# A change to a kernel

A Trainium2 kernel in raw Bass. Each change is traced through the code before it is run; then its result is given, and at the end why.

## The inputs

The reference program's inputs, by name, type and shape:

~~~text
x: float32 [8, 128, 256]
ctx_2048: float32 [8, 128, 256]
mask_BxS2_bf1: bool [8, 128]
L0_xattn_Wq: float32 [256, 256]
L0_xattn_bq: float32 [256]
L0_xattn_Wkv: float32 [256, 512]
L0_xattn_bkv: float32 [512]
L0_xattn_Wp: float32 [256, 256]
L0_xattn_bp: float32 [256]
L0_ffn_gate_w: float32 [8, 256]
L0_ffn_gate_proj_w: float32 [8, 176, 256]
L0_ffn_up_proj_w: float32 [8, 176, 256]
L0_ffn_down_proj_w: float32 [8, 256, 176]
L0_ffn_shared_gate_proj_w: float32 [704, 256]
L0_ffn_shared_up_proj_w: float32 [704, 256]
L0_ffn_shared_down_proj_w: float32 [256, 704]
L0_ffn_shared_expert_gate_w: float32 [1, 256]
L1_ffn_gate_weight: float32 [32, 256]
L1_ffn_gate_up_proj: float32 [32, 192, 256]
L1_ffn_down_proj: float32 [32, 256, 96]
L1_ffn_similarity: float32 [32, 32]
L2_xattn_ln_w: float32 [256]
L2_xattn_ln_b: float32 [256]
L2_xattn_wq: float32 [2048, 256]
L2_xattn_wq_scale: float32 []
L2_xattn_q_in_scale: float32 [256]
L2_xattn_wqx: float32 [2048, 256]
L2_xattn_wqx_scale: float32 []
L2_xattn_qx_in_scale: float32 [256]
L2_xattn_wk: float32 [1024, 256]
L2_xattn_wk_scale: float32 []
L2_xattn_k_in_scale: float32 [256]
L2_xattn_wv: float32 [1024, 256]
L2_xattn_wv_scale: float32 []
L2_xattn_v_in_scale: float32 [256]
L2_xattn_w_kv_x: float32 [2048, 256]
L2_xattn_qln_w: float32 [128]
L2_xattn_qln_b: float32 [128]
L2_xattn_kln_w: float32 [128]
L2_xattn_kln_b: float32 [128]
L2_xattn_qxln_w: float32 [128]
L2_xattn_qxln_b: float32 [128]
L2_xattn_kxln_w: float32 [128]
L2_xattn_kxln_b: float32 [128]
L2_xattn_wproj: float32 [256, 4096]
L2_xattn_proj_w_scale: float32 []
L2_xattn_proj_in_scale: float32 []
L2_xattn_proj_smooth: float32 [4096]
L2_ffn_Wg: float32 [8, 256, 256]
L2_ffn_Wu: float32 [8, 256, 256]
L2_ffn_Wd: float32 [8, 256, 256]
L2_ffn_Wr: float32 [256, 8]
L2_ffn_temperature: float32 [1]
L3_xattn_Wq: float32 [256, 256]
L3_xattn_Wk: float32 [256, 64]
L3_xattn_Wv: float32 [256, 64]
L3_xattn_Wo: float32 [256, 256]
L3_ffn_router_weight: float32 [64, 256]
L3_ffn_gate_up_proj: float32 [64, 256, 192]
L3_ffn_down_proj: float32 [64, 96, 256]
~~~

## The kernel

This version passes the check below. Parts that the changes do not touch are left out, as marked.

~~~python
from contextlib import ExitStack
import numpy as np
import concourse.bass as bass
from concourse import mybir
F32 = mybir.dt.float32
BF16 = mybir.dt.bfloat16
I16 = mybir.dt.int16
I32 = mybir.dt.int32
U8 = mybir.dt.uint8
U32 = mybir.dt.uint32
ALU = mybir.AluOpType
ACT = mybir.ActivationFunctionType
AX = mybir.AxisListType.X
P = 128
D = 256
KD = D // P
B = 8
T = B * P
LN_EPS = 1e-5
HALF = 512
class Program:
    def __init__(self, nc, ctx, dram, out):
        self.nc, self.ctx, self.dram, self.out = nc, ctx, dram, out
        self.sems = []
    def sem(self, name):
        self.sems.append(self.nc.alloc_semaphore(name=name))
        return self.sems[-1]
    def credit(self, eng, sem, n):
        cell = self.credits[:, self.n_credits:self.n_credits + 1]
        self.n_credits += 1
        if eng is self.nc.scalar:
            eng.activation(cell, self.ident[:, 0:1], ACT.Copy).then_inc(sem, n)
        else:
            eng.memset(cell, 0.0).then_inc(sem, n)
    def sb(self, name, shape, dt=F32):
        return self.ctx.enter_context(self.nc.sbuf_tensor(name, shape, dt))
# ... lines 37 to 42 left out
    ch, rest_in = Chain(pool, pg.sem("l2_split_steps")), pg.sem("l2_rest_in")
    pool.wait_ge(pg.l2_w_in, 16 * 3)
    for half, sets in enumerate((((K_, 0, 1), (Q_, 1024, 2)), ((V_, 0, 1), (QX, 1024, 2)))):
# ... lines 46 to 48 left out
        for which, base, n in sets:
# ... lines 50 to 61 left out
    pg.sems = []
# ... lines 63 to 65 left out
    pg.x = pg.sb("x_res", [P, B, D])
    pg.xn = pg.sb("x_norm", [P, B, D])
    pg.xnT = pg.sb("x_normT", [P, KD, T])
    pg.ident = pg.sb("ident", [P, P])
    pg.identb = pg.sb("identb", [P, P], BF16)
    pg.credits, pg.n_credits = pg.sb("credits", [P, 64]), 0
    pg.ctxt = pg.sb("ctx_tok", [P, B, D])
    pg.ctxT = pg.sb("ctxT", [P, KD, T])
    x_in, id0, id1, c_in, c_tr, c_ev = (pg.sem(n) for n in ("x_in", "id_zero", "id_set", "ctx_in", "ctx_turned", "ctx_kept"))
    with ExitStack() as st:
        ps = [st.enter_context(nc.psum_tensor(f"su_ps{i}", [P, HALF], F32)) for i in range(4)]
# ... lines 77 to 106 left out
def norm(pg, name, src, to_zero=None, raw_in=None):
# ... lines 108 to 110 left out
        pg.l2_w3 = pg.sb("l2_w3", [P, 3, KD, 6144], BF16)
        pg.l2_wx = pg.sb("l2_wx", [P, KD, 2048])
        pg.l2_in_scale = pg.sb("l2_in_scale", [P, 4 * KD])
        pg.l2_raw = raw_in.enter_context(nc.sbuf_tensor("l2_raw", [P, KD, 3072], F32))
        pg.l2_w_in = pg.nc.alloc_semaphore(name="l2_w_in")
# ... lines 116 to 120 left out
        rs = st.enter_context(nc.sbuf_tensor(f"{name}_rs", [P, 3, B], F32))
        ps = [st.enter_context(nc.psum_tensor(f"{name}_ps{i}", [P, HALF], F32)) for i in range(4)]
# ... lines 123 to 174 left out
def experts(pg, name, n_chunks, slots, body, weights, scratch, tiles, segments, pool_prog=None):
    nc = pg.nc
    moving = isinstance(tiles, int)
    w_in = [pg.sem(f"{name}_w_in{j}") for j in range(slots)]
    route_in = [pg.sem(f"{name}_route_in{j}") for j in range(2)]
    gu_done, silu_done, mul_done, h_done, slot_free, added = (
        pg.sem(f"{name}_{n}") for n in ("gu_done", "silu_done", "mul_done", "h_done", "slot_free", "added"))
    def loop(eng, start, count, step):
        def one(base, i=None):
# ... lines 184 to 196 left out
        def sb(n, shape, dt=F32):
            return st.enter_context(nc.sbuf_tensor(f"{name}_{n}", shape, dt))
# ... lines 199 to 208 left out
            def rows(at, n):
                return scratch[bass.ds(at, n), :].unsqueeze(1).to_broadcast([n, P // n, T])
# ... lines 211 to 300 left out
        self.eng, self.sem, self.n, self.base = eng, sem, 0, 0
    def add(self, ins):
        self.n += 1
        ins.then_inc(self.sem, 1)
    def wait(self):
        self.eng.wait_ge(self.sem, self.base + self.n)
    def link(self, ins):
        self.add(ins)
        self.wait()
def router(pg, name, E, rows, w_key, scratch, allocate, pool_prog, act_prog, vector_prog, pe_prog=None, sp_prog=None, slots=None):
# ... lines 311 to 314 left out
    r.name, r.E, r.pg = name, E, pg
    r.w_in, r.logits, r.steps, r.route, r.turned, r.kept, r.stored, r.consts, r.act_done, r.vec_done, r.pe_done, r.const_steps, r.const_in = (
        pg.sem(f"{name}_{s}") for s in ("w_in", "logits", "steps", "route", "turned", "kept", "stored", "consts",
                                        "act_done", "vec_done", "pe_done", "const_steps", "const_in"))
    with ExitStack() as st:
        def sb(m, shape, dt=F32):
            return st.enter_context(nc.sbuf_tensor(f"{name}_{m}", shape, dt))
        def psum(m, shape, dt=F32):
            return st.enter_context(nc.psum_tensor(f"{name}_{m}", shape, dt))
        n_logits = pg.dram[w_key].shape[2]
        r.w = sb("w", [P, KD, n_logits])
        r.io = sb("iota", [P, E])
# ... lines 327 to 329 left out
        r.at = sb("at", [P, B, 8], U32)
# ... lines 331 to 407 left out
        r.one = sb("one", [P, 2, B, E])
# ... lines 409 to 420 left out
    nc, E, K, S = pg.nc, 32, 8, 4
    THRESHOLD = 0.5
    def allocate(r, sb, psum):
        r.one = sb("one", [P, B, K, E])
# ... lines 425 to 433 left out
        r.rows = [psum(f"rows{i}", [P, HALF]) for i in range(2)]
# ... lines 435 to 469 left out
        one = r.one[:].rearrange("p b k e -> p (b k) e")
# ... lines 471 to 486 left out
        top, keep, kept_w, moved_w, seen = flat
# ... lines 488 to 512 left out
        r.one = sb("one", [P, 2, B, E])
# ... lines 514 to 556 left out
def carried(eng, body):
    body(0, 0, False, True)
    with eng.Fori(0, (B - 2) // 2) as i:
        body(i * 2 + 1, 1, True, True)
        body(i * 2 + 2, 0, True, True)
    body(B - 1, 1, True, True)
    body(B, 0, True, False)
def is_last(b):
    return isinstance(b, int) and b == B - 1
def behind(step, k, b, u, old, new, count):
    if k >= 0 and new:
        step(b, u, k)
    if k < 0 and old:
        step(b - 1, 1 - u, k + count)
def attention_l1(pg):
    nc, H, C = pg.nc, 8, 16
# ... lines 573 to 575 left out
    const, masks, qm_in, cb_in, vz_in, scores, maxed, nm_turned, augmented, shifted, exped, pv, recip, scaled, added = (
        pg.sem(f"l1x_{m}") for m in sems)
    with ExitStack() as st:
        def sb(m, shape, dt=F32):
            return st.enter_context(nc.sbuf_tensor(f"l1x_{m}", shape, dt))
        def psum(m, shape, dt=F32):
            return st.enter_context(nc.psum_tensor(f"l1x_{m}", shape, dt))
# ... lines 583 to 589 left out
        nm = sb("nm", [P, 2, KD, P])
        qa = sb("qa", [P, 2, D])
        pT = sb("pT", [P, 2, 4, KD, D])
        rec = sb("rec", [P, D])
        on = sb("on", [P, 2, D])
        ring = [psum(f"r{i}", [P, 2, 2 * D]) for i in range(3)]
        nmT = psum("nmT", [P, 2 * D])
        po = psum("po", [P, 2, D])
        block = st.enter_context(nc.Block())
        split = (slice(0, 1), slice(1, B))
        uses = []
        slot_of = {}
# ... lines 602 to 607 left out
        def freed(eng, kind, q, pr):
            u = slot_of[kind, q, pr]
            if u >= 3:
                k, q0, p0 = uses[u - 3]
                eng.wait_ge(maxed if k == "s" else exped, 2 * q0 + p0 + 1)
            return ring[u % 3]
        @block.gpsimd
        def _(pool):
# ... lines 616 to 618 left out
            for par in range(2):
                for j in range(4):
                    rows = slice(32 * j, 32 * j + 32)
                    g.affine_select(out=quarter[rows, par:par + 1], in_=quarter[rows, par:par + 1],
                                    compare_op=(ALU.is_gt if par == 0 else ALU.is_ge), fill=0.0,
                                    base=(C if par == 0 else -C), pattern=[[0, 1]],
# ... lines 625 to 636 left out
            for b in range(B):
                pool.wait_ge(scaled, b + 1)
                g.tensor_tensor(pg.x[:, b, :], pg.x[:, b, :], on[:, b % 2, :], ALU.add).then_inc(added, 1)
        @block.tensor
        def _(pe):
            def score(q, pr):
                b, par = divmod(q, 2)
                ps = freed(pe, "s", q, pr)
# ... lines 645 to 647 left out
                for mh in range(2):
                    for jj in range(2):
                        rows = slice(32 * (2 * pr + jj), 32 * (2 * pr + jj) + 32)
                        last = nc.tensor.matmul(ps[:, jj, mh * D:(mh + 1) * D], qm[rows, par, b, mh * P:(mh + 1) * P], cb[rows, par, b, :],
                                                start=True, stop=True)
                last.then_inc(scores, 1)
            def turn_max(q):
                pe.wait_ge(maxed, 2 * q + 2)
                if q >= 1:
                    pe.wait_ge(augmented, q)
                for mh in range(2):
                    last = nc.tensor.transpose(nmT[:, mh * P:(mh + 1) * P], nm[:, q % 2, mh, :], pg.ident[:])
                last.then_inc(nm_turned, 1)
            def shift(q, pr):
                b, par = divmod(q, 2)
                ps = freed(pe, "t", q, pr)
                if pr == 0:
                    pe.wait_ge(augmented, q + 1)
                for nh in range(2):
                    for jj in range(2):
                        rows = slice(32 * (2 * pr + jj), 32 * (2 * pr + jj) + 32)
                        last = nc.tensor.matmul(ps[:, jj, nh * D:(nh + 1) * D], cb[rows, par, b, nh * P:(nh + 1) * P], qa[rows, par, :],
                                                start=True, stop=True)
                last.then_inc(shifted, 1)
            def value(q):
                b, par = divmod(q, 2)
                pe.wait_ge(exped, 2 * q + 2)
                if par == 0 and b >= 1:
                    pe.wait_ge(scaled, b)
                if q == 0:
                    pe.wait_ge(vz_in, 2 + 2 + 2 * KD)
                for nh in range(KD):
                    for what in range(2):
                        for j in range(4):
                            rows = slice(32 * j, 32 * j + 32)
# ... lines 683 to 685 left out
                last.then_inc(pv, 1)
# ... lines 687 to 699 left out
        def _(act):
            act.wait_ge(masks, 2)
            for half in split:
                for par in range(2):
                    nc.scalar.activation(cb[:, par, half, :], pg.ctxt[:, half, :], ACT.Identity, scale=own[:, par:par + 1],
                                         bias=other[:, par:par + 1]).then_inc(cb_in, 1)
            for q in range(Q):
                for pr in range(2):
                    act.wait_ge(shifted, 2 * q + pr + 1)
                    if q >= 2:
                        act.wait_ge(pv, q - 1)
                    ps = ring[slot_of["t", q, pr] % 3]
                    nc.scalar.activation(pT[:, q % 2, 2 * pr:2 * pr + 2].rearrange("p j k n -> p (j k n)"),
                                         ps[:].rearrange("p j n -> p (j n)"), ACT.Exp).then_inc(exped, 1)
        @block.vector
        def _(dve):
# ... lines 716 to 719 left out
            for half in split:
                for par in range(2):
                    v.tensor_scalar(qm[:, par, half, :], pg.xn[:, half, :], quarter[:, par:par + 1], None, ALU.mult).then_inc(qm_in, 1)
            def top(q, pr):
                par = q % 2
                z = C * (1 - par)
                ps = ring[slot_of["s", q, pr] % 3]
                out = nm[:, par].rearrange("p m (j r) -> p j m r", r=32)[:, 2 * pr:2 * pr + 2, :, z]
                dve.wait_ge(scores, 2 * q + pr + 1)
                v.tensor_reduce(out, ps[:].rearrange("p j (m n) -> p j m n", m=2), AX, ALU.max, negate=True).then_inc(maxed, 1)
            def augment(q):
                b, par = divmod(q, 2)
                dve.wait_ge(nm_turned, q + 1)
                if q >= 2:
                    dve.wait_ge(shifted, 2 * (q - 1))
                if q == 0:
                    dve.wait_ge(qm_in, 4)
                v.tensor_tensor(qa[:, par, :], nmT[:, 0:D], qm[:, par, b, :], ALU.add).then_inc(augmented, 1)
            def scale(b):
                dve.wait_ge(pv, 2 * b + 2)
                v.reciprocal(rec[:], po[:, 1, :]).then_inc(recip, 1)
                dve.wait_ge(recip, b + 1)
                if b >= 2:
                    dve.wait_ge(added, b - 1)
                v.tensor_tensor(on[:, b % 2, :], po[:, 0, :], rec[:], ALU.mult).then_inc(scaled, 1)
            for i in range(Q + 3):
                if i < Q:
                    top(i, 0)
                if i >= 4 and i % 2 == 0:
                    scale((i - 4) // 2)
                if 0 <= i - 1 < Q:
                    augment(i - 1)
                if i < Q:
# ... lines 753 to 953 stand in the diff
    ch.link(v.tensor_scalar(step, step, 2.0 ** -6, 256.0, ALU.max, ALU.min))
    ch.link(v.scalar_tensor_tensor(out=wide, in0=step, scalar=1.5 * 2.0 ** 20, in1=z, op0=ALU.mult, op1=ALU.add))
    return v.scalar_tensor_tensor(out=out, in0=step, scalar=-1.5 * 2.0 ** 20, in1=wide, op0=ALU.mult, op1=ALU.add)
LNW, LNB, IN_SCALE, AFFINE, SMOOTH = 0, KD, 2 * KD, 2 * KD + 4 * KD, 2 * KD + 4 * KD + 8
N_COLS = SMOOTH + 32
Q_, QX, K_, V_ = range(4)
def attention_l2(pg):
    nc, G, DH = pg.nc, 8, 128
    U = 4
    W = U * DH
    SCALE = 1.0 / np.sqrt(DH)
    norm(pg, "l2xm", pg.xn)
    outer = ExitStack()
    with outer:
        def ob(m, shape, dt=F32):
            return outer.enter_context(nc.sbuf_tensor(f"l2x_{m}", shape, dt))
        wp = ob("wp", [P, 32, D], BF16)
# ... lines 971 to 973 left out
        cols_in, lnt, inverse, divided, steps, rounded, wp_kept = (
            pg.sem(f"l2q_{m}") for m in ("cols_in", "ln_affine", "inverse", "divided", "steps", "rounded", "wp_kept"))
        wp_in = [pg.sem(f"l2q_wp_in{i}") for i in range(2)]
        with ExitStack() as st:
            def sb(m, shape, dt=F32):
                return st.enter_context(nc.sbuf_tensor(f"l2q_{m}", shape, dt))
# ... lines 980 to 986 left out
            jobs = [(k, j) for k in range(KD) for j in range(4)]
            @block.sync
            def _(sp):
                sp.dma_start(cols[:], pg.dram["l2_cols"]).then_inc(cols_in, 16)
                sp.dma_start(scales[:], pg.dram["l2_scales"].unsqueeze(0).to_broadcast([P, 6])).then_inc(cols_in, 16)
                for q in range(16):
                    if q >= 2:
                        sp.wait_ge(wp_kept, q - 1)
                    sp.dma_start(wps[:, q % 2], pg.dram["l2_wp"][:, 2 * q:2 * q + 2, :]).then_inc(wp_in[q % 2], 16)
            @block.scalar
            def _(act):
                act.wait_ge(cols_in, 32)
                for k in range(KD):
                    nc.scalar.activation(lnT[:, k, :], pg.xnT[:, k, :], ACT.Identity, scale=cols[:, LNW + k:LNW + k + 1],
                                         bias=cols[:, LNB + k:LNB + k + 1]).then_inc(lnt, 1)
                act.wait_ge(inverse, 1)
                act.wait_ge(lnt, KD)
                for n, (k, j) in enumerate(jobs):
# ... lines 1005 to 1007 left out
                    nc.scalar.activation(z[:, n % 2], lnT[:, k, :], ACT.Copy, scale=rin[:, c:c + 1]).then_inc(divided, 1)
            @block.gpsimd
            def _(pool):
                def keep(q):
                    pool.wait_ge(wp_in[q % 2], 16 * (q // 2) + 16)
                    nc.gpsimd.tensor_copy(wp[:, 2 * q:2 * q + 2, :], wps[:, q % 2]).then_inc(wp_kept, 1)
# ... lines 1014 to 1017 left out
            def _(dve):
                ch = Chain(dve, steps)
                dve.wait_ge(cols_in, 32)
                nc.vector.reciprocal(rin[:], cols[:, IN_SCALE:IN_SCALE + 4 * KD]).then_inc(inverse, 1)
# ... lines 1022 to 1031 left out
        with ExitStack() as st:
            def sb(m, shape, dt=F32):
                return st.enter_context(nc.sbuf_tensor(f"l2x_{m}", shape, dt))
            def psum(m, shape, dt=F32):
                return st.enter_context(nc.psum_tensor(f"l2x_{m}", shape, dt))
# ... lines 1037 to 1040 left out
            half = sb("half", [P, 5, U])
            mv = sb("mv", [P, 4, U, 2])
            bn = sb("bn", [P, 4, U, 6])
            rs = sb("rs", [P, 4, 3, U])
            kT = sb("kT", [P, 2, G, P])
            qT = sb("qT", [P, 2, 4, U, P])
            v = pg.xnT
            mx = sb("mx", [P, 2, U])
            sm = sb("sm", [P, 2, U])
            rsm = sb("rsm", [P, 2, U])
            p, pT = (pg.xn[:, 4 * i:4 * i + 4, :].rearrange("p (i a) (c n) -> p i (a c) n", a=2, c=2) for i in range(2))
# ... lines 1052 to 1056 left out
            pr = [psum(f"pr{i}", [P, U, DH]) for i in range(2)]
            tr = psum("tr", [P, U, P])
            s_ps = [psum(f"s{i}", [P, U, P]) for i in range(2)]
            pt = psum("pt", [P, U, P])
            o_ps = psum("o", [P, U, P])
# ... lines 1062 to 1114 left out
            def _(pe):
                def fn(pi, ai, zi):
                    for t in range(8):
                        if pi is not None and t < 8:
# ... lines 1119 to 1121 left out
                            if side == 0 or 2 <= t < 6:
                                src = xq[:, (K_, K_, Q_, Q_, Q_, Q_, V_, V_)[t] if side == 0 else QX]
# ... lines 1124 to 1245 left out
                            nc.vector.tensor_reduce(mx[:, a % 2, :], s_ps[a % 2][:], AX, ALU.max, negate=True).then_inc(s["maxed"], 1)
# ... lines 1247 to 1273 left out
def attention_l0(pg):
    nc, H, C = pg.nc, 16, 16
    R = 3 * C
    outer = ExitStack()
    with outer:
        def ob(m, shape, dt=F32):
            return outer.enter_context(nc.sbuf_tensor(f"l0x_{m}", shape, dt))
        qT = ob("qT", [R, H, T], BF16)
        kT = ob("kT", [R, H, T], BF16)
# ... lines 1283 to 1286 left out
        wo = ob("wo", [P, KD, D])
# ... lines 1288 to 1290 left out
            def sb(m, shape, dt=F32):
                return st.enter_context(nc.sbuf_tensor(f"l0p_{m}", shape, dt))
            wq = sb("wq", [P, KD, D])
            wkv = sb("wkv", [P, KD, 2 * D])
            bias = sb("bias", [P, 3, D])
# ... lines 1296 to 1413 left out
            def sb(m, shape, dt=F32):
                return st.enter_context(nc.sbuf_tensor(f"l0m_{m}", shape, dt))
            def psum(m, shape, dt=F32):
                return st.enter_context(nc.psum_tensor(f"l0m_{m}", shape, dt))
            mx = sb("mx", [P, 4])
            bias = sb("bias", [P, 4])
            pf = sb("pf", [P, 4, T])
            pi = sb("pi", [P, 4, T], BF16)
            pT = sb("pT", [P, 4, B, P], BF16)
            sm = sb("sm", [P, 2, H])
            rs = sb("rs", [P, 2, H])
            on = sb("on", [P, 2, D])
            oT = sb("oT", [P, 2, KD, P])
# ... lines 1427 to 1454 left out
                def score(n):
                    b, h = divmod(n, H)
                    if n >= 3:
                        pe.wait_ge(s["exped"], n - 2)
                    for g in range(2):
                        last = nc.tensor.matmul(s_ps[n % 3][:, g * HALF:(g + 1) * HALF], qT[:, h, b * P:(b + 1) * P],
                                                kT[:, h, g * HALF:(g + 1) * HALF], start=True, stop=True)
                    last.then_inc(s["scores"], 1)
                def value(n):
                    b, h = divmod(n, H)
                    pe.wait_ge(moved[n % 4], 16 * (n // 4) + 16)
                    if h == 0 and b >= 1:
                        pe.wait_ge(s["scaled"], b)
                    for k in range(B):
                        last = nc.tensor.matmul(o_ps[:, h * C:(h + 1) * C], pT[:, n % 4, k, :], v[:, k, h * C:(h + 1) * C],
                                                start=(k == 0), stop=(k == B - 1))
                    last.then_inc(s["pv"], 1)
                def turn_output(b):
                    pe.wait_ge(s["scaled"], b + 1)
                    if b >= 1:
                        pe.wait_ge(s["added"], b)
                    for k in range(KD):
                        last = nc.tensor.transpose(f_ps[:, k * P:(k + 1) * P], on[:, b % 2, k * P:(k + 1) * P], pg.ident[:])
                    last.then_inc(s["o_turned"], 1)
                def output(b):
                    pe.wait_ge(s["o_kept"], 2 * b + 2)
                    for k in range(KD):
                        last = nc.tensor.matmul(f_ps[:, D:2 * D], oT[:, b % 2, k, :], wo[:, k, :], start=(k == 0), stop=(k == KD - 1))
                    last.then_inc(s["out"], 1)
# ... lines 1484 to 1494 left out
                def exps(n):
                    b, h = divmod(n, H)
                    act.wait_ge(s["biased"], n + 1)
                    if n >= 4:
                        act.wait_ge(s["rounded"], n - 3)
                    if h == 0 and b >= 2:
                        act.wait_ge(s["scaled"], b - 1)
                    nc.scalar.activation(pf[:, n % 4, :], s_ps[n % 3][:], ACT.Exp, scale=sq[:, b, h:h + 1], bias=bias[:, n % 4:n % 4 + 1],
                                         accum_out=sm[:, b % 2, h:h + 1]).then_inc(s["exped"], 1)
                def keep_output(b):
                    act.wait_ge(s["o_turned"], b + 1)
                    for k in range(KD):
                        nc.scalar.activation(oT[:, b % 2, k, :], f_ps[:, k * P:(k + 1) * P], ACT.Copy, scale=sv[:, k:k + 1]).then_inc(s["o_kept"], 1)
# ... lines 1508 to 1514 left out
                def top(n):
                    dve.wait_ge(s["scores"], n + 1)
                    if n >= 4:
                        dve.wait_ge(s["biased"], n - 3)
                    nc.vector.tensor_reduce(mx[:, n % 4:n % 4 + 1], s_ps[n % 3][:], AX, ALU.max).then_inc(s["maxed"], 1)
# ... lines 1520 to 1524 left out
                def scale(b):
                    dve.wait_ge(s["exped"], H * b + H)
                    nc.vector.reciprocal(rs[:, b % 2], sm[:, b % 2]).then_inc(s["recip"], 1)
                    dve.wait_ge(s["recip"], b + 1)
                    dve.wait_ge(s["pv"], H * b + H)
                    nc.vector.tensor_tensor(on[:, b % 2, :].rearrange("p (h c) -> p h c", c=C), o_ps[:, 0:D].rearrange("p (h c) -> p h c", c=C),
                                            rs[:, b % 2].unsqueeze(2).to_broadcast([P, H, C]), ALU.mult).then_inc(s["scaled"], 1)
                def add(b):
                    dve.wait_ge(s["out"], b + 1)
                    nc.vector.tensor_tensor(pg.x[:, b, :], pg.x[:, b, :], f_ps[:, D:2 * D], ALU.add).then_inc(s["added"], 1)
# ... lines 1535 to 1543 left out
def moe_l3(pg, xw, rows):
# ... lines 1545 to 1552 left out
    w_in = [pg.sem(f"l3m_w_in{i}") for i in range(LOADS)]
    gathered = [pg.sem(f"l3m_gathered{i}") for i in range(AHEAD)]
    put = [pg.sem(f"l3m_put{i}") for i in range(NY)]
    back = [pg.sem(f"l3m_back{i}") for i in range(B)]
    with ExitStack() as st:
        def sb(m, shape, dt=F32):
            return st.enter_context(nc.sbuf_tensor(f"l3m_{m}", shape, dt))
# ... lines 1560 to 1565 left out
        mask = sb("mask", [P, B, E], BF16)
# ... lines 1567 to 1570 left out
        before = sb("before", [P, P], BF16)
# ... lines 1572 to 1592 left out
        ps = [st.enter_context(nc.psum_tensor(f"l3m_ps{i}", [P, HALF], F32)) for i in range(8)]
# ... lines 1594 to 1729 left out
        def _(dve):
# ... lines 1731 to 1734 left out
            v.tensor_tensor(ex[:], lg, small[:, 0, :].unsqueeze(2).to_broadcast(wide), ALU.subtract).then_inc(s["shifted"], 1)
# ... lines 1736 to 1766 left out
            for r in range(rounds):
                top = v.max(lst[:, 8 * r:8 * r + 8], kb[:, r % 2, :])
# ... lines 1769 to 1771 left out
            top.then_inc(s["listed"], 1)
# ... lines 1773 to 1799 left out
            for t in range(B):
                dve.wait_ge(back[t], 16)
# ... lines 1802 to 1805 left out
def program(nc, dram, out):
    with ExitStack() as ctx:
        pg = Program(nc, ctx, dram, out)
        setup(pg)
        def scratch(name, rows):
            return nc.dram_tensor(name, (rows, T), F32, kind="Internal").ap()
        l3_rows = nc.dram_tensor("l3_rows", (8 * T + 4 * P, D), F32, kind="Internal").ap()
        pg.zero_row = pg.sb("zero_row", [P, D])
        pg.rows_zeroed = nc.alloc_semaphore(name="l3_rows_zeroed")
# ... lines 1815 to 1842 left out
def halves(w):
    return w.reshape(2, 128, w.shape[1]).transpose(1, 0, 2)
def ffn_chunks(gate, up, down, group, per):
# ... lines 1846 to 1851 left out
    gu = gu.transpose(0, 4, 3, 1, 2).reshape(-1, 128, 512)
    return np.concatenate([gu, d], 2)
def layout(v):
    a = {"x": v["x"], "ctx": v["ctx_2048"]}
    a["l0_wq"], a["l0_wkv"], a["l0_wp"] = (halves(v[f"L0_xattn_{n}"]) for n in ("Wq", "Wkv", "Wp"))
    a["l0_bias"] = np.stack([v["L0_xattn_bq"], v["L0_xattn_bkv"][:256], v["L0_xattn_bp"]])
    a["l0_bv"] = v["L0_xattn_bkv"][256:].reshape(2, 128).T
    pad = np.zeros((64, 256), np.float32)
    shared = [np.concatenate([w, pad])[None] for w in
              (v["L0_ffn_shared_gate_proj_w"], v["L0_ffn_shared_up_proj_w"], v["L0_ffn_shared_down_proj_w"].T)]
    a["l0_router"] = halves(np.concatenate([v["L0_ffn_gate_w"], v["L0_ffn_shared_expert_gate_w"]]).T)
    a["l0_ffn"] = np.concatenate([
        ffn_chunks(*shared, 1, 128),
        ffn_chunks(v["L0_ffn_gate_proj_w"], v["L0_ffn_up_proj_w"], v["L0_ffn_down_proj_w"].transpose(0, 2, 1), 8, 16)])
    a["l1_router"] = halves(v["L1_ffn_gate_weight"].T)
    a["l1_sim"] = v["L1_ffn_similarity"]
    w = v["L1_ffn_gate_up_proj"]
    a["l1_ffn"] = ffn_chunks(w[:, :96], w[:, 96:], v["L1_ffn_down_proj"].transpose(0, 2, 1), 4, 32)
    a["l2_router"] = halves(v["L2_ffn_Wr"])
    a["l2_temp"] = v["L2_ffn_temperature"]
    a["l2_ffn"] = ffn_chunks(v["L2_ffn_Wg"].transpose(0, 2, 1), v["L2_ffn_Wu"].transpose(0, 2, 1), v["L2_ffn_Wd"], 8, 16)
    a["l3_router"] = halves(v["L3_ffn_router_weight"].T)
    cols = [v["L2_xattn_ln_w"].reshape(2, 128), v["L2_xattn_ln_b"].reshape(2, 128)]
    cols += [v[f"L2_xattn_{n}_in_scale"].reshape(2, 128) for n in ("q", "qx", "k", "v")]
    cols += [v[f"L2_xattn_{n}ln_{c}"][None] for n in ("q", "qx", "k", "kx") for c in "wb"]
    cols += [v["L2_xattn_proj_smooth"].reshape(32, 128)]
    a["l2_cols"] = np.concatenate(cols).T
    a["l2_scales"] = np.stack([v["L2_xattn_wq_scale"], v["L2_xattn_wqx_scale"], v["L2_xattn_wk_scale"], v["L2_xattn_wv_scale"],
                               v["L2_xattn_proj_in_scale"], v["L2_xattn_proj_w_scale"]]).reshape(6)
    kv = v["L2_xattn_w_kv_x"]
    a["l2_w"] = halves(np.concatenate([v["L2_xattn_wk"], v["L2_xattn_wq"], v["L2_xattn_wv"], v["L2_xattn_wqx"]]).T)
# ... lines 1883 to 1892 stand in the diff
    a["l3_moe"] = np.concatenate([gu, down], 2).reshape(16, 4, 128, 640).transpose(0, 2, 1, 3).reshape(16, 128, 2560)
    return a
def kernel(**inputs):
    import concourse.bacc as bacc
    from concourse.bass_utils import run_bass_kernel_spmd
    nc = bacc.Bacc("TRN2", target_bir_lowering=False, num_devices=1)
    arrays, dram = {}, {}
    for name, a in layout({k: np.asarray(v) for k, v in inputs.items()}).items():
        a = np.ascontiguousarray(a)
        arrays[f"in_{name}"] = a
        dram[name] = nc.dram_tensor(f"in_{name}", a.shape, mybir.dt.from_np(a.dtype), kind="ExternalInput").ap()
    out = nc.dram_tensor("out", (B, P, D), F32, kind="ExternalOutput").ap()
    program(nc, dram, out)
    r = run_bass_kernel_spmd(nc, [arrays], core_ids=[0])
    return r.results[0]["out"]
~~~

## The check

Each version is built for the chip and then run in the instruction-level simulator with its race detector on. The run must end, and the outputs must be finite and agree with the reference within bounds. A version can fail by a data race, a semaphore race, a deadlock, NaN or inf, wrong values, a read of memory that it has not written, or a refusal by the build. The simulator fills memory that was never written with NaN and refuses most reads of bytes that still belong to an earlier tile.

## Change 1, to the kernel above

~~~diff
--- before.py
+++ after.py
@@ -753,201 +753,258 @@
                     top(i, 1)
 def attention_l3(pg):
     nc, G, J, C = pg.nc, 4, 4, 16
-    FMAX = float(np.finfo(np.float32).max)
-    names = ("w_in", "mask_in", "mask_step", "limits", "rel", "slopes", "proj", "proj_kept", "v_done", "v_kept", "scores", "biased", "steps", "maxed",
-             "exped", "p_turned", "p_kept", "pv", "scaled", "o_turned", "o_kept", "out", "added", "recips")
+    POS, HERE, MASKED, MAXIMUM = C, C + 1, C + 2, C + 3
+    FAR = -1e37
+    names = ("w_in", "mask_in", "places", "slopes", "zeroed", "ones_in", "steps", "q_aug", "k_aug", "proj", "proj_kept", "v_done", "v_kept",
+             "scores", "maxed", "nm_turned", "augmented", "shifted", "exped", "pv", "o_read", "o_back", "recip", "scaled", "o_turned", "o_kept",
+             "out", "added")
     s = {m: pg.sem(f"l3x_{m}") for m in names}
     with ExitStack() as st:
         def sb(m, shape, dt=F32):
             return st.enter_context(nc.sbuf_tensor(f"l3x_{m}", shape, dt))
         def psum(m, shape, dt=F32):
             return st.enter_context(nc.psum_tensor(f"l3x_{m}", shape, dt))
-        wq = sb("wq", [P, KD, G * P])
-        wk = sb("wk", [P, KD, G * P])
+        wq = sb("wq", [P, KD, J * P])
+        wk = sb("wk", [P, KD, P])
         wv = sb("wv", [P, KD, G * C])
         wo = sb("wo", [P, KD, D])
         mask = sb("mask", [P, T], U8)
-        lim = sb("lim", [P, T])
-        rel = sb("rel", [P, P])
-        slope = sb("slope", [P, G * J, P])
-        v = sb("v", [P, B, G * C])
-        qT = sb("qT", [P, 2, G, P])
-        kT = sb("kT", [P, 2, G, J, P])
-        sc = sb("sc", [P, 2, J, P])
-        p = sb("p", [P, G, J, P])
-        pT = sb("pT", [P, 2, J, P])
-        mx = sb("mx", [P, 2, J])
-        sm = sb("sm", [P, 2, G, J])
-        rs = sb("rs", [P, 2, G, J])
+        some = sb("some", [P, B])
+        place = sb("place", [P, P])
+        slope = sb("slope", [P, J])
+        sel = sb("sel", [P, 32])
+        coef = sb("coef", [P, 3])
+        across = sb("across", [P, P])
+        qaug = sb("qaug", [P, J, P])
+        kaug = sb("kaug", [P, T])
+        qT = sb("qT", [P, J, T])
+        kT = sb("kT", [P, T])
+        v = sb("v", [P, B, G, 2 * C])
+        nm = sb("nm", [P, 2, J, P])
+        qa = sb("qa", [P, 2, J, P])
+        pT = sb("pT", [P, 2, G, J * P])
+        oS = sb("oS", [P, 2, J * P])
+        rs = sb("rs", [P, J, G])
         on = sb("on", [P, 2, D])
         oT = sb("oT", [P, 2, KD, P])
-        pr = [psum(f"pr{i}", [P, G, P]) for i in range(2)]
-        s_ps = [psum(f"s{i}", [P, J, P]) for i in range(2)]
-        t_ps = [psum(f"t{i}", [P, J, P]) for i in range(2)]
-        o_ps = psum("o", [P, 512])
-        f_ps = psum("f", [P, 512])
+        ring = [psum(f"r{i}", [P, 2, J * P]) for i in range(2)]
+        nmT, po, bk, f = (psum(m, [P, J * P]) for m in ("nmT", "po", "bk", "f"))
+        banks = [ring[0][:, 0], ring[0][:, 1], ring[1][:, 0], ring[1][:, 1], nmT[:], po[:], bk[:], f[:]]
         block = st.enter_context(nc.Block())
+        jobs = [("q", 0, j) for j in range(J)] + [("k", 0, 0), ("k", 1, 0)] + [("q", 1, j) for j in range(J)]
+        kept_after = []
+        for what, half, j in jobs:
+            kept_after.append((kept_after[-1] if kept_after else 0) + (4 if what == "k" else 1))
+        uses = [(kind, q, pr) for i in range(B + 1) for kind, q in (("s", i), ("t", i - 1)) if 0 <= q < B for pr in range(2)]
+        slot_of = {u: n for n, u in enumerate(uses)}
+        def pair(kind, q, pr):
+            return ring[slot_of[kind, q, pr] % 2]
+        def freed(eng, kind, q, pr):
+            u = slot_of[kind, q, pr]
+            if u >= 2:
+                k, q0, p0 = uses[u - 2]
+                eng.wait_ge(s["maxed"] if k == "s" else s["exped"], 2 * q0 + p0 + 1)
+            return pair(kind, q, pr)
+        def tile(b):
+            return slice(b * P, (b + 1) * P)
+        def rows(g):
+            return slice(32 * g, 32 * g + 32)
         @block.sync
         def _(sp):
-            for m, t in (("l3_wq", wq), ("l3_wk", wk), ("l3_wv", wv), ("l3_wo", wo)):
+            for m, t in (("l3_wv", wv), ("l3_wq", wq), ("l3_wk", wk), ("l3_wo", wo)):
                 sp.dma_start(t[:], pg.dram[m]).then_inc(s["w_in"], 16)
-            sp.dma_start(mask[:], pg.dram["mask"].rearrange("b t -> (b t)").unsqueeze(0).to_broadcast([P, T])).then_inc(s["mask_in"], 16)
         @block.gpsimd
         def _(pool):
-            nc.gpsimd.iota(rel[:], [[1, P]], 0, -1, allow_small_or_imprecise_dtypes=True).then_inc(s["rel"], 1)
-            nc.gpsimd.memset(kT[:], 0.0).then_inc(s["rel"], 1)
-            pool.wait_ge(s["rel"], 2)
+            g_ = nc.gpsimd
+            g_.iota(place[:], [[1, P]], 0, 0, allow_small_or_imprecise_dtypes=True).then_inc(s["places"], 1)
             base = np.float32(2.0 ** (-8.0 / (G * J)))
-            for h in range(G * J):
-                nc.gpsimd.tensor_scalar(slope[:, h, :], rel[:], float(base ** np.float32(h + 1)), None, ALU.mult).then_inc(s["slopes"], 1)
+            pool.wait_ge(s["places"], 1)
+            for g in range(G):
+                for j in range(J):
+                    g_.memset(slope[rows(g), j:j + 1], float(base ** np.float32(g * J + j + 1))).then_inc(s["slopes"], 1)
+            pool.wait_ge(s["slopes"], G * J)
+            g_.memset(v[:], 1.0).then_inc(s["ones_in"], 1)
+            g_.memset(nm[:], 0.0).then_inc(s["zeroed"], 1)
         @block.tensor
         def _(pe):
             pe.wait_ge(s["w_in"], 64)
             for t in range(B):
                 for k in range(KD):
-                    last = nc.tensor.matmul(s_ps[0][:].rearrange("p j n -> p (j n)")[:, t * 64:(t + 1) * 64],
-                                            pg.ctxT[:, k, t * P:(t + 1) * P], wv[:, k, :], start=(k == 0), stop=(k == KD - 1))
+                    last = nc.tensor.matmul(banks[7][:, t * G * C:(t + 1) * G * C], pg.ctxT[:, k, tile(t)], wv[:, k, :],
+                                            start=(k == 0), stop=(k == KD - 1))
             last.then_inc(s["v_done"], 1)
-            def project(b):
-                pe.wait_ge(s["proj_kept"], b * 2 + 2)
-                for n, (w, src) in enumerate(((wq, pg.xnT), (wk, pg.ctxT))):
-                    for g in range(G):
-                        for k in range(KD):
-                            last = nc.tensor.matmul(pr[n][:, g, :], w[:, k, g * P:(g + 1) * P], src[:, k, bass.ds(b * P, P)],
-                                                    start=(k == 0), stop=(k == KD - 1))
-                    last.then_inc(s["proj"], 1)
-            def score(b, u, g):
-                pe.wait_ge(s["biased"], b * G + g + 1)
-                nc.tensor.matmul(s_ps[g % 2][:], qT[:, u, g, :], kT[:, u, g], start=True, stop=True).then_inc(s["scores"], 1)
-            def turn(b, u, g):
-                pe.wait_ge(s["exped"], b * G + g + 3)
-                pe.wait_ge(s["p_kept"], b * G + g + 3)
+            for n, (what, half, j) in enumerate(jobs):
+                if n == 7:
+                    pe.wait_ge(s["v_kept"], 1)
+                elif n >= 8:
+                    pe.wait_ge(s["proj_kept"], kept_after[n - 8])
+                w, src = (wq[:, :, tile(j)], pg.xnT) if what == "q" else (wk[:], pg.ctxT)
+                for k in range(KD):
+                    last = nc.tensor.matmul(banks[n % 8], w[:, k, :], src[:, k, half * HALF:(half + 1) * HALF], start=(k == 0), stop=(k == KD - 1))
+                last.then_inc(s["proj"], 1)
+            def score(b, pr):
+                ps = freed(pe, "s", b, pr)
+                if b == 0 and pr == 0:
+                    pe.wait_ge(s["proj_kept"], kept_after[-1])
                 for j in range(J):
-                    last = nc.tensor.transpose(t_ps[g % 2][:, j, :], p[:, g, j, :], pg.ident[:])
-                last.then_inc(s["p_turned"], 1)
-            def value(b, u, g):
-                pe.wait_ge(s["p_kept"], b * G + g + 5)
-                if g == 0:
-                    pe.wait_ge(s["scaled"], b + 1)
+                    for jj in range(2):
+                        g = 2 * pr + jj
+                        last = nc.tensor.matmul(ps[:, jj, tile(j)], qT[rows(g), j, tile(b)], kT[rows(g), tile(b)], start=True, stop=True)
+                last.then_inc(s["scores"], 1)
+            def turn_max(b):
+                pe.wait_ge(s["maxed"], 2 * b + 2)
+                if b >= 1:
+                    pe.wait_ge(s["augmented"], b)
                 for j in range(J):
-                    h = g * J + j
-                    last = nc.tensor.matmul(o_ps[:, h * C:(h + 1) * C], pT[:, g % 2, j, :],
-                                            v[:, bass.ds(b, 1), g * C:(g + 1) * C].rearrange("p o c -> p (o c)"), start=True, stop=True)
+                    last = nc.tensor.transpose(nmT[:, tile(j)], nm[:, b % 2, j, :], pg.ident[:])
+                last.then_inc(s["nm_turned"], 1)
+            def shift(b, pr):
+                ps = freed(pe, "t", b, pr)
+                pe.wait_ge(s["augmented"], b + 1)
+                for jj in range(2):
+                    g = 2 * pr + jj
+                    last = nc.tensor.matmul(ps[:, jj, :], kT[rows(g), tile(b)], qa[rows(g), b % 2].rearrange("p j q -> p (j q)"), start=True, stop=True)
+                last.then_inc(s["shifted"], 1)
+            def value(b):
+                pe.wait_ge(s["exped"], 2 * b + 2)
+                if b >= 1:
+                    pe.wait_ge(s["o_read"], b)
+                for g in range(G):
+                    last = nc.tensor.matmul(po[rows(g), :], v[:, b, g, :], pT[:, b % 2, g, :], start=True, stop=True)
                 last.then_inc(s["pv"], 1)
-            def turn_output(b, u):
-                pe.wait_ge(s["scaled"], b + 2)
-                pe.wait_ge(s["added"], b + 1)
+            def turn_back(b):
+                pe.wait_ge(s["o_read"], b + 1)
+                if b >= 1:
+                    pe.wait_ge(s["scaled"], b)
+                for j in range(J):
+                    last = nc.tensor.transpose(bk[:, tile(j)], oS[:, b % 2, tile(j)], pg.ident[:])
+                last.then_inc(s["o_back"], 1)
+            def turn_output(b):
+                pe.wait_ge(s["scaled"], b + 1)
+                if b >= 1:
+                    pe.wait_ge(s["added"], b)
                 for k in range(KD):
-                    last = nc.tensor.transpose(f_ps[:, k * P:(k + 1) * P], on[:, u, k * P:(k + 1) * P], pg.ident[:])
+                    last = nc.tensor.transpose(f[:, tile(k)], on[:, b % 2, tile(k)], pg.ident[:])
                 last.then_inc(s["o_turned"], 1)
-            def output(b, u):
+            def output(b):
                 pe.wait_ge(s["o_kept"], b + 1)
                 for k in range(KD):
-                    last = nc.tensor.matmul(f_ps[:, D:2 * D], oT[:, u, k, :], wo[:, k, :], start=(k == 0), stop=(k == KD - 1))
+                    last = nc.tensor.matmul(f[:, D:2 * D], oT[:, b % 2, k, :], wo[:, k, :], start=(k == 0), stop=(k == KD - 1))
                 last.then_inc(s["out"], 1)
-            def body(b, u, old, new):
-                if new:
-                    pe.wait_ge(s["proj_kept"], b * 2 + 4)
-                for g in range(G):
-                    if new:
-                        score(b, u, g)
-                    behind(turn, g - 2, b, u, old, new, G)
-                    if old and g == 3:
-                        turn_output(b - 1, 1 - u)
-                    if new and g == 1 and not is_last(b):
-                        project(b + 1)
-                    behind(value, g - 3, b, u, old, new, G)
-                    if old and g == 3:
-                        output(b - 1, 1 - u)
-            pe.wait_ge(s["v_kept"], 1)
-            project(0)
-            carried(nc.tensor, body)
+            for i in range(B + 3):
+                if i < B:
+                    score(i, 0)
+                if 0 <= i - 1 < B:
+                    turn_max(i - 1)
+                if i < B:
+                    score(i, 1)
+                if 0 <= i - 2 < B:
+                    value(i - 2)
+                if 0 <= i - 3 < B:
+                    turn_output(i - 3)
+                if 0 <= i - 1 < B:
+                    shift(i - 1, 0)
+                    shift(i - 1, 1)
+                if 0 <= i - 2 < B:
+                    turn_back(i - 2)
+                if 0 <= i - 3 < B:
+                    output(i - 3)
         @block.scalar
         def _(act):
-            act.wait_ge(s["rel"], 2)
+            act.dma_start(mask[:], pg.dram["mask"].rearrange("b t -> (b t)").unsqueeze(0).to_broadcast([P, T])).then_inc(s["mask_in"], 16)
+            act.wait_ge(s["ones_in"], 1)
             act.wait_ge(s["v_done"], 1)
-            nc.scalar.activation(v[:].rearrange("p b c -> p (b c)"), s_ps[0][:].rearrange("p j n -> p (j n)"), ACT.Copy).then_inc(s["v_kept"], 1)
-            act.wait_ge(s["v_kept"], 1)
-            pg.credit(nc.scalar, s["proj_kept"], 2)
-            def queries(b, u):
-                act.wait_ge(s["proj"], b * 2 + 1)
-                nc.scalar.activation(qT[:, u], pr[0][:], ACT.Copy, scale=0.25).then_inc(s["proj_kept"], 1)
-            def keys(b, u):
-                act.wait_ge(s["proj"], b * 2 + 2)
-                for j in range(J):
-                    rows = slice(32 * j, 32 * j + 32)
-                    last = nc.scalar.activation(kT[rows, u, :, j, :], pr[1][rows], ACT.Copy)
-                last.then_inc(s["proj_kept"], 1)
-            def exps(b, u, g):
-                act.wait_ge(s["maxed"], b * G + g + 1)
-                act.wait_ge(s["p_kept"], b * G + g + 1)
-                for j in range(J):
-                    last = nc.scalar.activation(p[:, g, j, :], sc[:, g % 2, j, :], ACT.Exp, bias=mx[:, g % 2, j:j + 1],
-                                                accum_out=sm[:, u, g, j:j + 1])
-                last.then_inc(s["exped"], 1)
-            def keep_output(b, u):
+            nc.scalar.activation(v[:, :, :, 0:C], banks[7].rearrange("p (b g c) -> p b g c", b=B, c=C), ACT.Copy).then_inc(s["v_kept"], 1)
+            def exps(b, pr):
+                act.wait_ge(s["shifted"], 2 * b + pr + 1)
+                if b >= 2:
+                    act.wait_ge(s["pv"], b - 1)
+                nc.scalar.activation(pT[:, b % 2, 2 * pr:2 * pr + 2, :], pair("t", b, pr)[:], ACT.Exp).then_inc(s["exped"], 1)
+            def read_output(b):
+                act.wait_ge(s["pv"], b + 1)
+                if b >= 2:
+                    act.wait_ge(s["o_back"], b - 1)
+                nc.scalar.activation(oS[:, b % 2, :], po[:], ACT.Copy).then_inc(s["o_read"], 1)
+            def keep_output(b):
                 act.wait_ge(s["o_turned"], b + 1)
-                nc.scalar.activation(oT[:, u].rearrange("p k n -> p (k n)"), f_ps[:, 0:D], ACT.Copy).then_inc(s["o_kept"], 1)
-            def body(b, u, old, new):
-                for g in range(G):
-                    if old and g == 3:
-                        keep_output(b - 1, 1 - u)
-                    if new:
-                        exps(b, u, g)
-                    if new and g == 1 and not is_last(b):
-                        queries(b + 1, 1 - u)
-                    if new and g == 2 and not is_last(b):
-                        keys(b + 1, 1 - u)
-            queries(0, 0)
-            keys(0, 0)
-            carried(nc.scalar, body)
+                if b >= 2:
+                    act.wait_ge(s["out"], b - 1)
+                nc.scalar.activation(oT[:, b % 2].rearrange("p k n -> p (k n)"), f[:, 0:D], ACT.Copy).then_inc(s["o_kept"], 1)
+            for i in range(1, B + 3):
+                if 0 <= i - 2 < B:
+                    read_output(i - 2)
+                if 0 <= i - 3 < B:
+                    keep_output(i - 3)
+                if 0 <= i - 1 < B:
+                    exps(i - 1, 0)
+                    exps(i - 1, 1)
         @block.vector
         def _(dve):
-            pg.credit(nc.vector, s["biased"], 2)
-            pg.credit(nc.vector, s["p_kept"], 4)
-            pg.credit(nc.vector, s["exped"], 2)
-            pg.credit(nc.vector, s["scaled"], 1)
-            pg.credit(nc.vector, s["added"], 1)
+            vec, ch = nc.vector, Chain(dve, s["steps"])
+            ch.link(vec.tensor_reduce(sel[:], pg.ident[:].rearrange("p (g r) -> p r g", r=32), AX, ALU.add))
+            ch.add(vec.tensor_tensor(coef[:, 0:1], sel[:, HERE:HERE + 1], sel[:, MAXIMUM:MAXIMUM + 1], ALU.add))
+            ch.add(vec.tensor_scalar(coef[:, 1:2], sel[:, HERE:HERE + 1], -1.0, None, ALU.mult))
+            ch.link(vec.tensor_scalar(coef[:, 2:3], sel[:, MASKED:MASKED + 1], -FAR, None, ALU.mult))
+            dve.wait_ge(s["places"], 1)
+            dve.wait_ge(s["slopes"], G * J)
+            ch.link(vec.tensor_scalar(across[:], place[:], coef[:, 1:2], sel[:, POS:POS + 1], ALU.mult, ALU.add))
+            for j in range(J):
+                ch.add(vec.tensor_scalar(qaug[:, j, :], across[:], slope[:, j:j + 1], sel[:, MASKED:MASKED + 1], ALU.mult, ALU.add))
+            ch.wait()
+            def keep(n):
+                what, half, j = jobs[n]
+                dve.wait_ge(s["proj"], n + 1)
+                if what == "q":
+                    ps = banks[n % 8].rearrange("p (b q) -> p b q", q=P)
+                    vec.scalar_tensor_tensor(out=qT[:, j, half * HALF:(half + 1) * HALF].rearrange("p (b q) -> p b q", q=P), in0=ps, scalar=0.25,
+                                             in1=qaug[:, j:j + 1, :].to_broadcast([P, HALF // P, P]), op0=ALU.mult, op1=ALU.add).then_inc(s["proj_kept"], 1)
+                else:
+                    for i in range(4):
+                        b = 4 * half + i
+                        vec.scalar_tensor_tensor(out=kT[:, tile(b)], in0=banks[n % 8][:, tile(i)], scalar=some[:, b:b + 1], in1=kaug[:, tile(b)],
+                                                 op0=ALU.mult, op1=ALU.add).then_inc(s["proj_kept"], 1)
             dve.wait_ge(s["mask_in"], 16)
-            nc.vector.tensor_scalar(lim[:], mask[:], -1.0, FMAX, ALU.add, ALU.mult).then_inc(s["mask_step"], 1)
-            dve.wait_ge(s["mask_step"], 1)
-            nc.vector.scalar_tensor_tensor(out=lim[:], in0=mask[:], scalar=FMAX, in1=lim[:], op0=ALU.mult, op1=ALU.add).then_inc(s["mask_step"], 1)
-            dve.wait_ge(s["mask_step"], 2)
-            dve.wait_ge(s["slopes"], G * J)
-            def scores(b, u, g):
-                n = b * G + g
-                dve.wait_ge(s["scores"], n + 1)
-                dve.wait_ge(s["exped"], n + 1)
-                nc.vector.tensor_tensor(sc[:, g % 2], s_ps[g % 2][:], slope[:, g * J:(g + 1) * J, :], ALU.add).then_inc(s["biased"], 1)
-                dve.wait_ge(s["biased"], n + 3)
-                nc.vector.tensor_tensor(sc[:, g % 2], sc[:, g % 2], lim[:, bass.ds(b * P, P)].unsqueeze(1).to_broadcast([P, J, P]),
-                                        ALU.min).then_inc(s["steps"], 1)
-                dve.wait_ge(s["steps"], n + 1)
-                nc.vector.tensor_reduce(mx[:, g % 2, :], sc[:, g % 2], AX, ALU.max, negate=True).then_inc(s["maxed"], 1)
-            def keep(b, u, g):
-                dve.wait_ge(s["p_turned"], b * G + g + 1)
-                nc.vector.tensor_copy(pT[:, g % 2], t_ps[g % 2][:]).then_inc(s["p_kept"], 1)
-            def scale(b, u):
-                dve.wait_ge(s["exped"], b * G + G + 2)
-                nc.vector.reciprocal(rs[:, u], sm[:, u]).then_inc(s["recips"], 1)
-                dve.wait_ge(s["recips"], b + 1)
-                dve.wait_ge(s["pv"], b * G + G)
-                nc.vector.tensor_tensor(on[:, u, :].rearrange("p (h c) -> p h c", c=C), o_ps[:, 0:D].rearrange("p (h c) -> p h c", c=C),
-                                        rs[:, u].rearrange("p g j -> p (g j)").unsqueeze(2).to_broadcast([P, G * J, C]), ALU.mult).then_inc(s["scaled"], 1)
-            def add(b, u):
+            mask3, kaug3 = (a[:].rearrange("p (b k) -> p b k", k=P) for a in (mask, kaug))
+            ch.add(vec.tensor_reduce(some[:], mask3, AX, ALU.max))
+            ch.link(vec.tensor_scalar(kaug[:], mask[:], -1.0, coef[:, 2:3], ALU.add, ALU.mult))
+            ch.link(vec.tensor_scalar(across[:], place[:], sel[:, POS:POS + 1], coef[:, 0:1], ALU.mult, ALU.add))
+            ch.link(vec.tensor_tensor(kaug3, kaug3, across[:].unsqueeze(1).to_broadcast([P, B, P]), ALU.add))
+            ch.link(vec.tensor_tensor(kaug3, kaug3, some[:].unsqueeze(2).to_broadcast([P, B, P]), ALU.mult))
+            for n in range(len(jobs)):
+                keep(n)
+            dve.wait_ge(s["zeroed"], 1)
+            def top(b, pr):
+                dve.wait_ge(s["scores"], 2 * b + pr + 1)
+                out = nm[:, b % 2].rearrange("p j (g r) -> p g j r", r=32)[:, 2 * pr:2 * pr + 2, :, MAXIMUM]
+                vec.tensor_reduce(out, pair("s", b, pr)[:].rearrange("p g (j k) -> p g j k", k=P), AX, ALU.max, negate=True).then_inc(s["maxed"], 1)
+            def augment(b):
+                dve.wait_ge(s["nm_turned"], b + 1)
+                if b >= 2:
+                    dve.wait_ge(s["shifted"], 2 * (b - 1))
+                vec.tensor_tensor(qa[:, b % 2], nmT[:].rearrange("p (j q) -> p j q", q=P), qT[:, :, tile(b)], ALU.add).then_inc(s["augmented"], 1)
+            def scale(b):
+                dve.wait_ge(s["o_back"], b + 1)
+                back = bk[:].rearrange("p (j g r) -> p j g r", g=G, r=32)
+                vec.reciprocal(rs[:], back[:, :, :, C]).then_inc(s["recip"], 1)
+                dve.wait_ge(s["recip"], b + 1)
+                if b >= 2:
+                    dve.wait_ge(s["o_turned"], b - 1)
+                vec.tensor_tensor(on[:, b % 2, :].rearrange("p (g j c) -> p j g c", g=G, c=C), back[:, :, :, 0:C],
+                                  rs[:].unsqueeze(3).to_broadcast([P, J, G, C]), ALU.mult).then_inc(s["scaled"], 1)
+            def add(b):
                 dve.wait_ge(s["out"], b + 1)
-                xb = pg.x[:, bass.ds(b, 1), :].rearrange("p o d -> p (o d)")
-                nc.vector.tensor_tensor(xb, xb, f_ps[:, D:2 * D], ALU.add).then_inc(s["added"], 1)
-            def body(b, u, old, new):
-                for g in range(G):
-                    if old and g == 3:
-                        scale(b - 1, 1 - u)
-                    if new:
-                        scores(b, u, g)
-                    behind(keep, g - 2, b, u, old, new, G)
-                    if old and g == 3:
-                        add(b - 1, 1 - u)
-            carried(nc.vector, body)
+                vec.tensor_tensor(pg.x[:, b, :], pg.x[:, b, :], f[:, D:2 * D], ALU.add).then_inc(s["added"], 1)
+            for i in range(B + 4):
+                if 0 <= i - 3 < B:
+                    scale(i - 3)
+                if 0 <= i - 4 < B:
+                    add(i - 4)
+                if i < B:
+                    top(i, 0)
+                if 0 <= i - 1 < B:
+                    augment(i - 1)
+                if i < B:
+                    top(i, 1)
 def quantize(nc, ch, z, step, wide, out):
     v = nc.vector
     ch.link(v.tensor_scalar(step.bitcast(I16), z.bitcast(I16), 0x7F80, None, ALU.bitwise_and))
@@ -1883,10 +1940,11 @@
     a["l2_wx"] = halves(kv.T)
     a["l2_wp"] = v["L2_xattn_wproj"].T.reshape(32, 128, 256).transpose(1, 0, 2)
     a["mask"] = v["mask_BxS2_bf1"].view(np.uint8)
-    def head_blocks(w, repeat):
-        w = np.concatenate([w.reshape(256, -1, 1, 16), np.zeros((256, w.shape[1] // 16, 1, 16), np.float32)], 3)
-        return halves(np.repeat(w, repeat, 2).reshape(256, -1))
-    a["l3_wq"], a["l3_wk"] = head_blocks(v["L3_xattn_Wq"], 1), head_blocks(v["L3_xattn_Wk"], 4)
+    def head_blocks(w, order):
+        w = w.reshape(256, -1, 16)[:, order]
+        return halves(np.concatenate([w, np.zeros_like(w)], 2).reshape(256, -1))
+    a["l3_wq"] = head_blocks(v["L3_xattn_Wq"], [4 * g + j for j in range(4) for g in range(4)])
+    a["l3_wk"] = head_blocks(v["L3_xattn_Wk"], list(range(4)))
     a["l3_wv"], a["l3_wo"] = halves(v["L3_xattn_Wv"]), halves(v["L3_xattn_Wo"])
     gu = v["L3_ffn_gate_up_proj"].reshape(64, 2, 128, 192).transpose(0, 2, 1, 3).reshape(64, 128, 384)
     down = np.concatenate([v["L3_ffn_down_proj"], np.zeros((64, 32, 256), np.float32)], 1)
~~~

### Trace

1. Hunks.
- Hunk 1 rewrites `attention_l3`.
  - New SBUF: `some, place, sel, coef, across, qaug, kaug, nm, qa, oS`; `v` becomes `[P,B,G,32]`.
  - PSUM: `ring` 2×2 banks plus `nmT, po, bk, f`, 8 banks, aliased as `banks[0..7]`.
  - Credits and `Fori` loops give way to unrolled loops with absolute counts. The mask DMA moves to the ACT queue.
- Hunk 2 changes `head_blocks`. `l3_wq` is ordered j-major with 512 columns, and `l3_wk` has 128 columns, matching `wq`/`wk`.

2. Projection jobs.
- `jobs`: n=0..3 q half 0, n=4,5 k, n=6..9 q half 1. `kept_after` = 1,2,3,4,8,12,13,14,15,16.
- n=7 reuses `f` after `v_kept` 1.
- n=8 waits `proj_kept` 1 (bank 0 read), n=9 waits 2 (bank 1 read).
- `score(0,0)` waits 16, so every projection bank is drained. Later PE writes to `nmT`, `po`, `bk`, `f` follow this wait.
- The copy into `v` waits `ones_in` and `v_done`. `value(0)` sees `v` through the PE's `v_kept` wait at n=7.

3. Pool.
- Each `slope` memset hits its own cell on partitions 32g..32g+31.
- `place` is read after `places` 1, and `slope` after 16.
- `nm` is zeroed, and `dve.wait_ge(s["zeroed"], 1)` precedes `top(0,0)`.
- All four weight DMAs share `w_in`, and the wait is for the full 64.

4. DVE prologue, neighbours.
- `sel` is linked before the `coef` writes. The link on `coef[:,2]` waits for count 4, which covers all three.
- `across` is rewritten only after `ch.wait()` behind the `qaug` reads.
- `some` is added, and the next link covers it. The last `kaug` op is linked before `keep`.
- `augment(0)` reads `qT`, written on the same engine. It waits `nm_turned` 1, and that PE increment follows the PE's wait on `proj_kept` 16, so the read is ordered transitively.

5. Ring slots.
- `uses` = s00,s01,s10,s11,t00,t01,s20,s21,t10,t11,… The slot equals pr, and each use waits on the reader two uses earlier.
- PE order: i=0 s00,s01; i=1 s10, turn_max0, s11, t00, t01; this matches `uses`.
- s10 waits `maxed` 1, t00 waits `maxed` 3 (top(1,0)), s20 waits `exped` 1, t10 waits `maxed` 5.
- Last: t70 is use 30 and waits on use 28 = t60, `exped` 13.
- Row tiles: jj=0,1 write different banks. Successive uses of one bank with the same jj use the same rows and are separated by waits.
- `value` writes four column tiles of `po` with K=128. The Trainium skill, "PSUM — Partial Sum Buffer", allows different column tiles in one bank and warns only of row tiles.

6. Deadlock walk.
- PE i=1: s11 needs top(0,1). `shift(0,0)` needs `augmented` 1 and `maxed` 3. DVE i=1 runs top(1,0), augment(0), top(1,1), and each of these has its PE producer earlier.
- PE i=2: value(0) needs `exped` 2 (ACT i=1). shift(1) needs augment(1) and top(2,·). turn_back(0) needs read_output(0), first in ACT i=2.
- PE i=3: s30 needs `exped` 3. ACT i=2 runs exps(1,0) after shift(1,0), which is already issued. turn_output(0) needs scale(0), first in DVE i=3, which needs `o_back` 1 from PE i=2.
- ACT i=3: read_output(1), keep_output(0), exps(2). The producers value(1), turn_output(0), shift(2) come in the same PE order.
- DVE i=4: scale(1), add(0); both producers are in PE i=3. turn_output(1) waits `added` 1. No cycle appears.
- Tail: add(7) at DVE i=11 waits `out` 8 from PE i=10.

7. Buffer reuse.
- `nm[b%2]`: top(2,0) overwrites what turn_max(0) read. augment(0) earlier waited `nm_turned` 1.
- `nmT`: turn_max(b) waits `augmented` b.
- `qa`: `shifted` 2(b−1), which is 2 for b=2, both shifts of block 0.
- `pT`: `pv` b−1. `po`: `o_read` b. `oS`: `o_back` b−1. `bk`: `scaled` b, and the multiply follows the reciprocal through `recip`.
- `on`: `o_turned` b−1. `oT`: `out` b−1.
- `f`: turn_output(b) waits `added` b; keep_output reads after `o_turned`; output waits `o_kept` b+1; add waits `out`. No two engines share the bank at once.
- `rs` is now single. Does reciprocal(1) overwrite it while multiply(0) still reads it, both on DVE? reciprocal(1) waits `o_back` 2. turn_back(1) waited `scaled` 1 before incrementing it, which orders the two.
- `pg.x[:, b]` is written once per b.

8. Operands.
- Each DVE op has at most one PSUM tensor input.
- The two-SBUF-input ops all start at partition 0.
- `on` view `p j g c` and `back[...,0:C]` have three free dims, shape [P,4,4,16].
- The reduce input is [P,2,4,128] and the output [P,2,4].
- Matmul N is 512 or less. `v[:,b,g,:]` gives M=32 at partition 32g.
- All of `po` and `bk` is written before it is read, as is all of `ring`.

9. Values, row r within a 32-row group.
- `sel[p,r]` = 1 when p%32 = r. The weight columns r≥16 are zero.
- `qaug`: row 16 = slope, row 17 = −q·slope, row 18 = 1, row 19 = 0.
- `kaug`: row 16 = key position, rows 17 and 19 = 1, row 18 = (mask−1)·1e37.
- Score = q·k/4 + slope·(k−q) + mask term. The old `rel` was column minus partition, k−q, so the bias agrees.
- Slope index g·J+j+1 equals the old h+1, and `wq` block j, group g holds head 4g+j.
- The old layout paired head h=g·J+j with which key head? Old `kT[rows j, g, j]` came from `pr[1][:, g]`, key head g. The new code uses `kT[rows(g)]`, key head g.
- −max goes to `nm` column g·32+19, the transpose puts it on row 19, and `kaug` row 19 = 1 applies it in `shift`.
- Masked keys give about −1e37, finite, and Exp returns 0.
- A fully masked block has `some`=0, so `kT` is zero, every probability is 1, and the result is uniform. The old min with −FMAX gave the same.
- The denominator is column C of the ones in `v`; the maximum contributes about 1, so it is positive.
- `on` column g·64+j·16+c matches the old h·16+c.
- The mask is read as 0/1 bytes, which the old `lim` formula also assumed.

10. Semaphores.
- The count rises from 24 to 28. The release of semaphores in `program` and the start of `Chain` are left out.
- `v_kept` has one increment.
- `proj_kept` comes from one engine. The waits at 1, 2 and 16 fall at job ends.
- `slopes` is waited at the full 16.

11. Weighing. No fault was found in the printed lines. The riskiest new accesses are the single `rs`, closed by `pe.wait_ge(s["scaled"], b)` in `turn_back`, and the reuse of `f` at job 7, closed by `pe.wait_ge(s["v_kept"], 1)`. Residual risk lies in builder checks on the uint8 reduce, the partition-96 operands and the 4-D access patterns. The version is expected to pass.

Verdict before the run: it passes the check (chance of passing: 70 in 100).

### Result

The version passed the check. It also gave the right result on a Trainium2 chip.

## Why change 1 passed

A near version failed with a data race:

~~~text
RaceCondition: Serialization hazard (Pool instruction with Q7 core 2 writing SBUF partitions 32-47 then Pool instruction with Q7 core 0 writing SBUF partitions 32-47): the earlier instruction is Pool instruction #1292 and engine Pool is only synchronized with Pool instructions through #1291 when the current instruction issues; two Q7 cores both reading, or both writing, the same 16 SBUF partitions at the same time can corrupt data and hang the Pool engine (seen on trn2 hardware). Make the Pool engine wait for the earlier instruction's completion before it issues the current one.
Earlier instruction:
[cut]
~~~

From that version to this one:

~~~diff
--- before.py
+++ after.py
@@ -819,7 +819,9 @@
             g_.iota(place[:], [[1, P]], 0, 0, allow_small_or_imprecise_dtypes=True).then_inc(s["places"], 1)
             base = np.float32(2.0 ** (-8.0 / (G * J)))
+            pool.wait_ge(s["places"], 1)
             for g in range(G):
                 for j in range(J):
                     g_.memset(slope[rows(g), j:j + 1], float(base ** np.float32(g * J + j + 1))).then_inc(s["slopes"], 1)
+            pool.wait_ge(s["slopes"], G * J)
             g_.memset(v[:], 1.0).then_inc(s["ones_in"], 1)
             g_.memset(nm[:], 0.0).then_inc(s["zeroed"], 1)
~~~

The weakest place was the Pool queue, where partition-sliced memsets stand between full-tile instructions. The near version lacked `pool.wait_ge(s["places"], 1)` and `pool.wait_ge(s["slopes"], G * J)`. Its message names two Pool writes to partitions 32-47, by Q7 core 2 and then by core 0.

The likely pair is the full-width `g_.iota(place[:], ...)` and the first `slope[rows(g), j:j + 1]` memset with g=1, whose start partition is 32. The `places` wait closes that pair. The `slopes` wait at 16 closes the reverse join, from the sliced memsets to `g_.memset(v[:], 1.0)`; that side alone was not run.

The rule comes from the message: two Q7 cores must not both write, or both read, the same 16 partitions at once, so Pool waits for the earlier instruction's completion. The tensors differ, so disjoint bytes do not help.

The Trainium skill, "GPSIMD Engine Reference", says consecutive Pool instructions are no barrier between cores.

The old Pool code of `attention_l3` used full-width instructions only, so no such pair arose there. This version also ran correctly on a chip.

The trace in hindsight. The forecast was right, but it did not rest on the two Pool waits that decide the case. Step 3 closed the memsets with "hits its own cell" and never examined their Pool neighbours; step 11 ranked `rs` and `f` as riskiest. Steps 5 to 7 closed the cross-engine races and the deadlock walk soundly.

Step 9's pairing holds: old `wq` block g held heads 4g..4g+3, so head h=g·J+j is 4g+j, and it met key head g. Step 4 rested on the partly printed `Chain`, step 10 on left-out semaphore release. The pass settles the uint8 reduce, partition-96 operands, 4-D patterns and the 28 semaphores.

To carry over. Where a change puts a Pool instruction that starts at a partition other than 0 next to a full-width Pool instruction, check for a completion wait on Pool between them, even when they touch different tensors.
